# A change to a kernel

A Trainium2 kernel in Tile. Each change is traced through the code before it is run; then its result is given, and at the end why.

## The inputs

The reference program's inputs, by name, type and shape:

~~~text
x: float32 [4, 512, 512]
ctx_1024: float32 [4, 512, 256]
L0_xattn_Wq: float32 [128, 256]
L0_xattn_bq: float32 [128]
L0_xattn_Wk: float32 [128, 256]
L0_xattn_bk: float32 [128]
L0_ffn_ln1_w: float32 [512]
L0_ffn_ln2_w: float32 [512]
L0_ffn_wq: float32 [512, 2048]
L0_ffn_wk: float32 [512, 2048]
L0_ffn_wv: float32 [512, 2048]
L0_ffn_wo: float32 [2048, 512]
L0_ffn_gate_w: float32 [16, 512]
L0_ffn_eg_w: float32 [16, 352, 512]
L0_ffn_eu_w: float32 [16, 352, 512]
L0_ffn_ed_w: float32 [16, 512, 352]
L0_ffn_sg_w: float32 [704, 512]
L0_ffn_su_w: float32 [704, 512]
L0_ffn_sd_w: float32 [512, 704]
~~~

## The kernel

This version passes the check below. Parts that the changes do not touch are left out, as marked.

~~~python
import math
from contextlib import ExitStack
import concourse.bass as bass
import concourse.tile as tile
from concourse import mybir
from concourse.masks import make_identity
from concourse._compat import with_exitstack
F16 = mybir.dt.float16
F32 = mybir.dt.float32
I32 = mybir.dt.int32
U32 = mybir.dt.uint32
AF = mybir.ActivationFunctionType
ALU = mybir.AluOpType
AX = mybir.AxisListType
P = 128
B, S, D = 4, 512, 512
T = B * S
C = D // P
NT = S // P
CC = 256 // P
H, HD = 16, 128
G = 8
HG = H // G
GW = HG * HD
E, K, I = 16, 6, 352
SI = 704
G2 = 2 * I
IP = 3 * P
SR = SI - 5 * P
LB = T // P
CAP = 832
FB = CAP // P
HB = CAP - FB * P
CUTS = (0, FB // 2 * P, CAP)
CW = CAP - CUTS[1]
ON = 60
ROWS = E * T + 1
WS = 256.0
HS = 16.0
VS = 64.0
PS = 4096.0
GS = 8.0
LAG = 1
MLAG = 2
PSC = 1.0 / (HS * WS)
@with_exitstack
def xattn_moe_block_kernel(ctx: ExitStack, tc: tile.TileContext, x, ctxT, wqkx, bqk, ln1, ln2,
                           wqk, wv, wo, gate, ew0, ew1, ed, sgu, sd, out, stop=None):
    nc = tc.nc
    const = ctx.enter_context(tc.tile_pool(name="const", bufs=1))
    hpool = ctx.enter_context(tc.tile_pool(name="hpool", bufs=4))
    dram = ctx.enter_context(tc.tile_pool(name="dram", bufs=1, space=bass.MemoryType.DRAM))
    psum = ctx.enter_context(tc.tile_pool(name="psum", bufs=1, space=bass.MemoryType.PSUM))
    NB = dict(a=3, s=3, w=2)
    def bank(tag, name):
        return psum.tile([P, 512], F32, tag=tag, name=name, bufs=NB[tag])
    pin = tc.keep_in_program_order
    def split(hi, lo, src, scale):
        return (nc.scalar.activation(hi, src, AF.Copy, scale=scale),
                nc.vector.scalar_tensor_tensor(lo, src, scale, hi, ALU.mult, ALU.subtract))
    def split1(hi, lo, src, eng=nc.vector):
        nc.scalar.activation(hi, src, AF.Copy)
        eng.tensor_tensor(lo, src, hi, ALU.subtract)
    def mm3(o, terms, start=True, stop=True, hold=None):
        n = len(terms)
        for j, (lh, ll, rh, rl) in enumerate(terms):
            ins = nc.tensor.matmul(o, lh, rh, start=start and j == 0, stop=False)
            if hold and j == 0:
                after(ins, hold)
            nc.tensor.matmul(o, lh, rl, start=False, stop=False)
            ins = nc.tensor.matmul(o, ll, rh, start=False, stop=stop and j == n - 1)
        return ins
    def flip(o, i):
        return nc.sync.dma_start_transpose(out=o, in_=i)
    def after(ins, first):
        tc.add_manual_dep(ins.ins, first.ins.name,
                          mybir.DependencyInfo(mybir.DependencyClass.NoSync, mybir.DependencyReason.DATA),
                          reason="order on the queue")
    mhalf = const.tile([P, NT], F32, name="mhalf")
    nc.vector.memset(mhalf, -0.5)
    def rsqrt(o, v, eps):
        n = o.shape[1]
        nc.vector.tensor_scalar(o, v, eps, None, ALU.add)
        nc.gpsimd.tensor_tensor(o, o, mhalf[:, :n], ALU.pow)
    ident = const.tile([P, P], F32, name="ident")
    make_identity(nc, ident)
    tri = const.tile([P, P], F32, name="tri")
# ... lines 88 to 90 left out
    causal = const.tile([P, S], F32, name="causal")
    nc.vector.memset(causal, 0.0)
    nc.vector.tensor_scalar(causal[:, S - P:], tri, -1e9, None, ALU.mult)
    su = const.tile([P, P], F16, name="su")
    nc.vector.tensor_copy(su, tri)
    onesm = const.tile([P, P], F16, name="onesm")
    nc.vector.memset(onesm, 1.0)
    ioi = const.tile([P, E], I32, name="ioi")
    nc.gpsimd.iota(ioi, pattern=[[1, E]], base=0, channel_multiplier=0)
    ioe = const.tile([P, E], F32, name="ioe")
    nc.vector.tensor_copy(ioe, ioi)
    kp1 = const.tile([P, K], F32, name="kp1")
    nc.vector.tensor_scalar(kp1, ioe[:, :K], 1.0, None, ALU.add)
    ebase = const.tile([P, E], F32, name="ebase")
    nc.vector.tensor_scalar(ebase, ioe, float(T), 1.0, ALU.mult, ALU.add)
    iopi = const.tile([P, 1], I32, name="iopi")
    nc.gpsimd.iota(iopi, pattern=[[0, 1]], base=0, channel_multiplier=1)
    iop = const.tile([P, 1], F32, name="iop")
    nc.vector.tensor_copy(iop, iopi)
    hid_d = [dram.tile([P, NT, D], F32, name=f"hid_d{b}") for b in range(B)]
    x1_d = [dram.tile([P, NT, D], F32, name=f"x1_d{b}") for b in range(B)]
    wqk_d = [dram.tile([P, 2048], F16, name=f"wqk_d{h}") for h in range(H)]
    wv_d = [dram.tile([P, 8 * GW], F16, name=f"wv_d{g}") for g in range(G)]
    wo_d = [dram.tile([P, 2 * HG * D], F16, name=f"wo_d{g}") for g in range(G)]
    xs_d = dram.tile([ROWS, 2 * D], F16, name="xs_d")
    r_d = [dram.tile([P, NT, D], F32, name=f"r_d{b}") for b in range(B)]
    y_d = dram.tile([E * CAP + 1, D], F32, name="y_d")
    yo_d = dram.tile([ROWS, D], F32, name="yo_d")
    cw = const.tile([P, B * NT, K], F32, name="cw")
    tid = const.tile([P, B * NT, K], F32, name="tid")
    slot = const.tile([P, B * NT, K], F32, name="slot")
    slotu = const.tile([P, B * NT, K], U32, name="slotu")
    macc = const.tile([P, E], F16, name="macc0")
    nc.vector.memset(macc, 0.0)
    scat = []
    zz = {}
    hT = [None] * B
    h2T = [None] * B
    rctx = ctx.enter_context(ExitStack())
    rp = rctx.enter_context(tc.tile_pool(name="rp", bufs=1, reuse_waits="tile"))
    h2ps = {}
    bctx = ctx.enter_context(ExitStack())
    def bpool(name, bufs=2):
        return bctx.enter_context(tc.tile_pool(name=name, bufs=bufs, reuse_waits="tile"))
    actx = ctx.enter_context(ExitStack())
    ap_ = actx.enter_context(tc.tile_pool(name="ap", bufs=1, side="right", reuse_waits="tile"))
    at_ = actx.enter_context(tc.tile_pool(name="at", bufs=2, side="right", reuse_waits="tile"))
    asm = actx.enter_context(tc.tile_pool(name="asm", bufs=4, side="right", reuse_waits="tile"))
    stg = bpool("stg")
    wp = bpool("wp")
    wg = bpool("wg")
    hq = bpool("hq")
    vp = bpool("vp")
    he = bpool("he")
    ht = bpool("ht")
    bsm = bpool("bsm", 5)
    xp = bpool("xp")
    x2p = bpool("x2p", 1)
    def ctx_load(b):
        t = stg.tile([P, 1024], F32, tag="st", name="ct32").rearrange("p (c s) -> p c s", c=CC)
        nc.sync.dma_start(t, ctxT[b])
        return t
    ct0 = ctx_load(0)
    wx32 = at_.tile([P, 2 * CC * P], F32, tag="f", name="wx32")
    nc.sync.dma_start(wx32, wqkx.rearrange("p a c d -> p (a c d)"))
    wxp = ap_.tile([P, 2, 2 * CC * P], F16, name="wxp")
    split(wxp[:, 0], wxp[:, 1], wx32, WS)
    bx = ap_.tile([P, 2], F32, name="bx")
    nc.sync.dma_start(bx, bqk)
    ln1b = ap_.tile([P, D], F32, name="ln1b")
    early_st = {}
    def xattn(b):
        ct32 = ctx_load(b) if b else ct0
        xt = (ap_ if b else x2p).tile([P, NT, D], F32, tag="xt" if b else "x2", name=f"xt{b}")
        nc.sync.dma_start(xt, x[b].rearrange("(t p) d -> p t d", p=P))
        if b == 0:
            nc.sync.dma_start(ln1b, ln1.partition_broadcast(P))
            for nm, src in (("wqk0", wqk[0]), ("wv0", wv[0])):
                t = vp.tile([P, NT, 2, GW], F16, tag="vt", name=f"{nm}_st")
                early_st[nm] = t.rearrange("p t a d -> p (t a d)").bitcast(F32)
                nc.sync.dma_start(early_st[nm], src)
        ctp = ap_.tile([P, 2, CC, S], F16, name="ctp")
        for j, ins in enumerate(split(ctp[:, 0], ctp[:, 1], ct32, HS)):
            if b == 1:
                after(ins, zz["sm", 0][j])
        spare = dict(pm=[(he, "pe3"), (xp, "h2"), (he, "pe3"), (xp, "x1t")],
                     lx=[(wg, "wo")], pn=[(hq, "qk0"), (hq, "qk1")], lh=[(he, "pn3"), (rp, "h2p")])
        spare.update(hu=spare["pm"], qf=spare["pm"], hd=spare["lx"], hh=spare["lh"])
        used = {}
        def tmp(nm, dt):
            n = 1024 if dt is F16 else S
            if b:
                return at_.tile([P, n], dt, tag="h" if dt is F16 else "f", name=nm)
            i = used[nm] = used.get(nm, -1) + 1
            if nm in ("lx", "hd"):
                if i % 2 == 0:
                    used[nm, 0] = wg.tile([P, 1024], F32, tag="wo", name=nm)
                return used[nm, 0][:, i % 2 * S:(i % 2 + 1) * S]
            pool, tag = spare[nm][i % len(spare[nm])]
            return pool.tile([P, n], dt, tag=tag, name=nm, bufs={"h2": 1, "x1t": 1, "h2p": 4}.get(tag))
        def pair(t):
            return t, t[:, :S], t[:, S:]
        lnp, ptp = ((ap_ if b else ht).tile([P, 2 * C, S], F16, tag=nm if b else "pt", name=f"{nm}{b}")
                    for nm in ("lnp", "ptp"))
        rs = asm.tile([P, NT], F32, name="rs4", bufs=2)
        nb = asm.tile([P, NT], F32, name="nb4", bufs=2)
        def stats():
            mv = asm.tile([P, NT, 2], F32, name="mvs", bufs=2)
            for m in range(NT):
                st = asm.tile([P, 6], F32, name="st")
                ins = nc.vector.bn_stats(st, xt[:, m, :])
                if b == 1 and m == 0:
                    after(ins, zz["hh", 0])
                nc.vector.bn_aggr(mv[:, m, :], st)
            zz["rs", b] = nc.vector.tensor_scalar(rs, mv[:, :, 1], 1e-5, 1.0 / (WS * WS), ALU.add, ALU.mult)
            nc.gpsimd.tensor_tensor(rs, rs, mhalf, ALU.pow)
            nc.vector.scalar_tensor_tensor(nb, mv[:, :, 0], -1.0, rs, ALU.mult, ALU.mult)
        def layer_norm(m):
            lx = tmp("lx", F32)
            nc.gpsimd.tensor_scalar(lx, xt[:, m, :], rs[:, m:m + 1], nb[:, m:m + 1], ALU.mult, ALU.add)
            lh, hi, lo = pair(tmp("lh", F16))
            nc.scalar.activation(hi, xt[:, m, :], AF.Identity, bias=nb[:, m:m + 1], scale=rs[:, m:m + 1])
            (nc.gpsimd if b or m > 1 else nc.vector).tensor_tensor(lo, lx, hi, ALU.subtract)
            flip(lnp[:, :, m * P:(m + 1) * P], lh)
        if b == 0:
            stats()
# ... lines 217 to 219 left out
        for a in range(2):
            ps = bank("a", f"xq{b}_{a}")
            w0 = [a * CC * P + c * P for c in range(CC)]
            mm3(ps, [(wxp[:, 0, w0[c]:w0[c] + P], wxp[:, 1, w0[c]:w0[c] + P],
                      ctp[:, 0, c, :], ctp[:, 1, c, :]) for c in range(CC)],
                hold=zz["xm", 0, 3] if b == 1 and a >= 1 else None)
            t = ap_.tile([P, 2, S], F16, name=f"xqk{a}", bufs=2)
            qf = tmp("qf", F32)
            ins = nc.vector.tensor_scalar(qf, ps, PSC, bx[:, a:a + 1], ALU.mult, ALU.add)
            if b == 0:
                after(ins, zz["rs", 0])
            split1(t[:, 0], t[:, 1], qf)
            qk.append(t)
        if b == 0:
            after(nc.vector.tensor_scalar(ln1b, ln1b, HS, None, ALU.mult), zz["rs", 0])
        yield
        for m in range(NT):
            ml = slice(m * P, (m + 1) * P)
            if b:
                if m == 0:
                    stats()
                layer_norm(m)
# ... lines 242 to 244 left out
            nm = asm.tile([P, 1], F32, name="nm")
# ... lines 246 to 249 left out
            sm = asm.tile([P, 1], F32, name="sm")
            nc.scalar.activation(pm, ps, AF.Exp, bias=nm, accum_out=sm)
            rc = asm.tile([P, 1], F32, name="rc")
            nc.vector.reciprocal(rc, sm)
            nc.vector.tensor_scalar(rc, rc, PS, None, ALU.mult)
            pn, hi, lo = pair(tmp("pn", F16))
            zz["sm", b] = split(hi, lo, pm, rc)
            zz["ptp", b] = flip(ptp[:, :, ml], pn)
            yield
        hT[b] = hpool.tile([P, 2 * C, S], F16, tag="hT", name=f"hT{b}")
        for t in range(NT):
            ps = bank("w", f"xm{b}_{t}")
            tl = slice(t * P, (t + 1) * P)
            xv = xt[:, t, :]
            zz["xm", b, t] = mm3(ps, [(lnp[:, c, tl], lnp[:, C + c, tl], ptp[:, c], ptp[:, C + c]) for c in range(C)])
            nc.vector.scalar_tensor_tensor(xv, ps, 1.0 / (WS * PS), xv, ALU.mult, ALU.add)
            q = nc.gpsimd if b else nc.sync
            q.dma_start(x1_d[b][:, t, :], xv)
            st = asm.tile([P, 6], F32, name="st")
            nc.vector.bn_stats(st, xv)
            mv = asm.tile([P, 2], F32, name="mv")
            nc.vector.bn_aggr(mv, st)
            r2 = asm.tile([P, 2], F32, name="r2")
            nc.vector.tensor_scalar(r2[:, 0:1], mv[:, 1:2], 1e-5, None, ALU.add)
            nc.vector.tensor_scalar(r2[:, 1:2], mv[:, 1:2], 1.0 + 1e-6, 1e-11, ALU.mult, ALU.add)
            nc.gpsimd.tensor_tensor(r2, r2, mhalf[:, :2], ALU.pow)
# ... lines 276 to 278 left out
            nb = asm.tile([P, 1], F32, name="nb")
# ... lines 280 to 290 left out
    if stop == "A":
        for b in range(B):
            for _ in xattn(b):
                pass
        return
    bg = [xattn(b) for b in range(B)]
    def step(b, n=1):
        for _ in range(n):
            next(bg[b], None)
    step(0, 99)
    ln2b = const.tile([P, D], F32, name="ln2b")
    nc.sync.dma_start(ln2b, ln2.partition_broadcast(P))
    after(nc.vector.tensor_scalar(ln2b, ln2b, HS, None, ALU.mult), zz["sm", 0][1])
    zrow = xp.tile([1, D], F32, tag="x1t", name="zrow", bufs=1)
    nc.vector.memset(zrow, 0.0)
    nc.gpsimd.dma_start(y_d[0:1, :], zrow)
    nc.gpsimd.dma_start(yo_d[0:1, :], zrow)
    g32 = const.tile([P, C * E], F32, name="g32")
    nc.sync.dma_start(g32, gate)
    gtp = const.tile([P, 2, C, E], F16, name="gtp")
    gtf = gtp.rearrange("p a c e -> p a (c e)")
    for j, ins in enumerate(split(gtf[:, 0], gtf[:, 1], g32, WS)):
        after(ins, zz["sm", 0][j])
    step(1, 1 + 2 * NT)
    shx = {}
    def shared_pool():
        actx.close()
        sp = ctx.enter_context(tc.tile_pool(name="sp", bufs=1, side="right", reuse_waits="tile"))
        shx["p"] = ctx.enter_context(tc.tile_pool(name="ac0", bufs=1, side="right", reuse_waits="tile"))
        shw = shx["w"] = sp.tile([P, 2, C * 2 * SI], F16, name="shw")
        sdw = shx["d"] = sp.tile([P, 2, 6 * D], F16, name="sdw")
        for j in range(0, C * 2 * SI, 1024):
            pieces.append((shw[:, :, j:min(j + 1024, C * 2 * SI)], sgu[:, j:min(j + 1024, C * 2 * SI)]))
        for j in range(0, 6 * D, 1024):
            pieces.append((sdw[:, :, j:j + 1024], sd[:, j:j + 1024]))
    def fetch(b, pool, tag, n, src, scr, nm):
        w = pool.tile([P, 2, n], F16, tag=tag, name=f"{nm}_{b}")
        if b > 0:
            nc.gpsimd.dma_start(w.rearrange("p a n -> p (a n)"), scr)
            return w
        first = nm in early_st
        if first:
            st_ = early_st[nm]
        else:
            st_ = stg.tile([P, 1024], F32, tag="st", name=f"{nm}_st")
            ins = nc.sync.dma_start(st_[:, :n], src)
            if nm == "wqk1":
                after(ins, zz["hT", 0])
        for j, ins in enumerate(split(w[:, 0], w[:, 1], st_[:, :n], WS)):
            if first:
                after(ins, zz["sm", 0][j])
        ins = (nc.sync if nm == "wqk0" else nc.gpsimd).dma_start(scr, w.rearrange("p a n -> p (a n)"))
        if nm != "wqk0":
            zz["pad"] = ins
        if nm == "wqk0":
            after(ins, zz["ptp", 0])
        return w
    pieces = []
    loaded = []
    def shared_weights():
        if loaded:
            dst, st_ = loaded.pop()
            for ins in split(dst[:, 0], dst[:, 1], st_, WS):
                pin(ins)
            if not pieces:
                nc.vector.tensor_copy(dst[SR:, 0, D:], dst[:SR, 1, D:])
        if pieces:
            dst, src = pieces.pop(0)
            n = src.shape[1]
            st_ = stg.tile([P, 1024], F32, tag="st", name="shst")[:, :n]
            pin(nc.gpsimd.dma_start(st_, src))
            loaded.append((dst, st_))
    def scatter(n):
        while scat and n:
            tt, k = scat.pop(0)
            ins = nc.gpsimd.indirect_dma_start(
                out=xs_d, out_offset=bass.IndirectOffsetOnAxis(ap=slotu[:, tt, k:k + 1], axis=0),
                in_=h2ps[tt], in_offset=None)
            tc.declare_no_dep(ins.ins, group="scat", reason="the slots differ")
            tc.add_to_no_dep_group("scat", ins.ins)
            scats.append(ins)
            n -= 1
    scats = []
    def pad_rows(e):
        r = e * T + CAP + 1 - 3 * HB
        dst = xs_d[r:r + 3 * HB, :].rearrange("r d -> (r d)").rearrange("(p a n) -> p a n", p=P, a=2)
        src = causal[:, :S - P].bitcast(F16).unsqueeze(1).to_broadcast([P, 2, 2 * (S - P)])
        after(nc.gpsimd.dma_start(dst, src), zz["pad"])
    def route1(b, x2):
        ms = bsm.tile([P, NT], F32, name="rms")
        for t in range(NT):
            sq = xp.tile([P, D], F16, tag="h2", name="rsq", bufs=1)
            nc.scalar.activation(sq, x2[:, t, :], AF.Square, scale=1.0 / math.sqrt(D),
                                 accum_out=ms[:, t:t + 1])
        rr = bsm.tile([P, NT], F32, name="rrs")
        rsqrt(rr, ms, 1e-6)
        h2T[b] = hpool.tile([P, 2 * C, S], F16, tag="hT", name=f"h2T{b}")
        for t in range(NT):
            tt = b * NT + t
            tl = slice(t * P, (t + 1) * P)
            h2 = xp.tile([P, D], F32, tag="h2", name="h2", bufs=1)
            nc.vector.scalar_tensor_tensor(h2, x2[:, t, :], rr[:, t:t + 1], ln2b, ALU.mult, ALU.mult)
            h2p = h2ps[tt] = rp.tile([P, 2 * D], F16, tag="h2p", name="h2p", bufs=4)
            split1(h2p[:, :D], h2p[:, D:], h2, nc.vector if b == B - 1 else nc.gpsimd)
            zz["flip"] = flip(h2T[b][:, :, tl], h2p)
            x1t = xp.tile([P, D], F32, tag="x1t", name="x1t", bufs=1)
            nc.gpsimd.dma_start(x1t, x1_d[b][:, t, :])
            nc.gpsimd.tensor_tensor(x1t, x1t, x2[:, t, :], ALU.add)
            nc.gpsimd.dma_start(r_d[b][:, t, :], x1t)
    def route2(b):
        lg = bank("s", f"lg{b}")
        for t in range(NT):
            tl = slice(t * P, (t + 1) * P)
            n = 0
            for c in range(C):
                for a in range(2):
                    for e in range(2):
                        nc.tensor.matmul(lg[:, t * E:(t + 1) * E], h2T[b][:, a * C + c, tl], gtp[:, e, c, :],
                                         start=n == 0, stop=n == 15)
                        n += 1
        bs = slice(b * NT, (b + 1) * NT)
        lgv = lg[:, :NT * E].rearrange("p (t e) -> p t e", e=E)
        mx = rp.tile([P, NT], F32, name="gmx", bufs=1)
        nc.vector.tensor_reduce(mx, lgv, AX.X, ALU.max)
        pr = rp.tile([P, NT, E], F32, name="gpr", bufs=1)
        nc.vector.tensor_tensor(pr, lgv, mx.unsqueeze(2).to_broadcast([P, NT, E]), ALU.subtract)
        nc.scalar.activation(pr, pr, AF.Exp, scale=PSC)
        sm = rp.tile([P, NT], F32, name="gsm", bufs=1)
        nc.vector.tensor_reduce(sm, pr, AX.X, ALU.add)
        rc = rp.tile([P, NT], F32, name="grc", bufs=1)
        nc.vector.reciprocal(rc, sm)
        nc.vector.tensor_tensor(pr, pr, rc.unsqueeze(2).to_broadcast([P, NT, E]), ALU.mult)
        v8 = rp.tile([P, NT, 8], F32, name="v8", bufs=1)
        i8 = rp.tile([P, NT, 8], U32, name="i8", bufs=1)
        for t in range(NT):
            nc.vector.max(v8[:, t, :], pr[:, t, :])
            nc.vector.max_index(i8[:, t, :], v8[:, t, :], pr[:, t, :])
        sv = rp.tile([P, NT], F32, name="gsv", bufs=1)
        nc.vector.tensor_reduce(sv, v8[:, :, :K], AX.X, ALU.add)
        rv = rp.tile([P, NT], F32, name="grv", bufs=1)
        nc.vector.reciprocal(rv, sv)
        ix = rp.tile([P, NT, K], F32, name="ix", bufs=1)
        nc.vector.tensor_copy(ix, i8[:, :, :K])
        oh = rp.tile([P, NT * K, E], F32, name="oh", bufs=1)
        nc.vector.tensor_tensor(
            oh, ix.rearrange("p t k -> p (t k)").unsqueeze(2).to_broadcast([P, NT * K, E]),
            ioe.unsqueeze(1).to_broadcast([P, NT * K, E]), ALU.is_equal)
        mf = rp.tile([P, NT, E], F32, name="mf", bufs=1)
        nc.vector.tensor_reduce(mf, oh.rearrange("p (t k) e -> p t e k", k=K), AX.X, ALU.add)
        mm = rp.tile([P, NT, E], F16, name="mm", bufs=1)
        nc.vector.tensor_copy(mm, mf)
        cs = mf
        for sft in (1, 2, 4, 8):
            nx = rp.tile([P, NT, E], F32, name="rcs", bufs=2)
            nc.vector.tensor_copy(nx[:, :, :sft], cs[:, :, :sft])
            nc.gpsimd.tensor_tensor(nx[:, :, sft:], cs[:, :, sft:], cs[:, :, :E - sft], ALU.add)
            cs = nx
        nc.gpsimd.tensor_tensor(cs, cs, mf, ALU.mult)
        nc.gpsimd.tensor_tensor(pr, pr, rv.unsqueeze(2).to_broadcast([P, NT, E]), ALU.mult)
        zz[b] = oh, mm, cs, pr
    def route3(b):
        nonlocal macc
        oh, mm, cs, pr = zz[b]
        bs = slice(b * NT, (b + 1) * NT)
        rk = bank("s", f"rk{b}")
        for t in range(NT):
            o = rk[:, t * E:(t + 1) * E]
            nc.tensor.matmul(o, su, mm[:, t, :], start=True, stop=False)
            nc.tensor.matmul(o, onesm, macc, start=False, stop=True)
            m2 = const.tile([P, E], F16, name=f"macc{b}_{t}")
            nc.gpsimd.tensor_tensor(m2, macc, mm[:, t, :], ALU.add)
            macc = m2
        rb = rp.tile([P, NT, E], F32, name="rb", bufs=1)
        nc.vector.tensor_tensor(rb, rk[:, :NT * E].rearrange("p (t e) -> p t e", e=E),
                                ebase.unsqueeze(1).to_broadcast([P, NT, E]), ALU.add)
        o4 = oh.rearrange("p (t k) e -> p t k e", k=K)
        w4 = rp.tile([P, NT * K, E], F32, name="w4", bufs=1)
        for t in range(NT):
            nc.vector.tensor_tensor(o4[:, t], cs[:, t, :].unsqueeze(1).to_broadcast([P, K, E]),
                                    kp1.unsqueeze(2).to_broadcast([P, K, E]), ALU.is_equal)
        for dst, val in ((slot, rb), (cw, pr)):
            for t in range(NT):
                nc.gpsimd.tensor_tensor(w4[:, t * K:(t + 1) * K, :], o4[:, t],
                                        val[:, t, :].unsqueeze(1).to_broadcast([P, K, E]), ALU.mult)
            nc.vector.tensor_reduce(dst[:, bs, :].rearrange("p t k -> p (t k)"), w4, AX.X, ALU.add)
        nc.gpsimd.tensor_tensor(w4, oh, ioe.unsqueeze(1).to_broadcast([P, NT * K, E]), ALU.mult)
        nc.vector.tensor_reduce(tid[:, bs, :].rearrange("p t k -> p (t k)"), w4, AX.X, ALU.add)
        nc.vector.tensor_copy(slotu[:, bs, :], slot[:, bs, :])
        for t in range(NT):
            for k in range(K):
                scat.append((b * NT + t, k))
    x2s, vts, aos, qks, pts = {}, {}, {}, {}, {}
    def values(b, g):
        hb = hT[b]
        wvt = fetch(b, wg, "wv", C * GW, wv[g], wv_d[g], f"wv{g}").rearrange("p a (c d) -> p a c d", c=C)
        vt = vts[b, g] = vp.tile([P, NT, 2, GW], F16, tag="vt", name="vt")
        for t2 in range(0, NT, 2):
            if t2:
                yield
            ps = bank("a", f"v{b}_{g}_{t2}").rearrange("p (t d) -> p t d", t=2)
            for t in range(t2, t2 + 2):
                tl = slice(t * P, (t + 1) * P)
                mm3(ps[:, t - t2], [(hb[:, c, tl], hb[:, C + c, tl], wvt[:, 0, c], wvt[:, 1, c])
                                    for c in range(C)])
            split(vt[:, t2:t2 + 2, 0], vt[:, t2:t2 + 2, 1], ps, VS * PSC)
    def queries(b, h):
        hb = hT[b]
        wt = fetch(b, wp, "wqk", 1024, wqk[h], wqk_d[h], f"wqk{h}").rearrange("p l (a c d) -> p l a c d", a=2, c=C)
        qk = qks[b, h] = []
        pss = [bank("a", f"qk{b}_{h}_{a}") for a in range(2)]
        w = S // 2 if b == h == 0 else S
        for j in range(0, S, w):
            if j:
                yield
            for a in range(2):
                mm3(pss[a][:, j:j + w], [(wt[:, 0, a, c], wt[:, 1, a, c], hb[:, c, j:j + w], hb[:, C + c, j:j + w])
                                         for c in range(C)])
        for a, ps in enumerate(pss):
            t = hq.tile([P, 2, S], F16, tag=f"qk{a}", name=f"qkt{a}")
            split(t[:, 0], t[:, 1], ps, PSC * (4.0 / math.sqrt(HD) if a == 0 else 0.25))
            qk.append(t)
    def scores(b, h):
        qk = qks[b, h]
        pt = pts[b, h] = ht.tile([P, 2 * NT, S], F16, tag="pt", name="pt")
        for t in range(NT):
            w = (t + 1) * P
            tl = slice(t * P, w)
            if t == 2:
                ps = low
            else:
                ps = bank("s", f"sc{b}_{h}_{t}")
            if t == 0:
                low, ps = ps[:, P:], ps[:, :P]
            nc.tensor.matmul(ps[:, :w], qk[0][:, 0, tl], qk[1][:, 0, :w], start=True, stop=False)
            nc.tensor.matmul(ps[:, :w], qk[0][:, 0, tl], qk[1][:, 1, :w], start=False, stop=False)
            nc.tensor.matmul(ps[:, :w], qk[0][:, 1, tl], qk[1][:, 0, :w], start=False, stop=True)
            nm = bsm.tile([P, 1], F32, name="bnm")
            pe = he.tile([P, w], F32, tag=f"pe{t}", name=f"pe{t}")
            nc.vector.tensor_tensor_reduce(pe, ps[:, :w], causal[:, S - w:], -1.0, 3e38, ALU.add, ALU.min, nm)
            sm = bsm.tile([P, 1], F32, name="bsum")
            nc.scalar.activation(pe, pe, AF.Exp, bias=nm, scale=-1.0, accum_out=sm)
            rc = bsm.tile([P, 1], F32, name="brc")
            nc.vector.reciprocal(rc, sm)
            nc.vector.tensor_scalar(rc, rc, PS, None, ALU.mult)
            pn = he.tile([P, 2 * w], F16, tag=f"pn{t}", name=f"pn{t}")
            pv = pn.rearrange("p (k a q) -> p k a q", a=2, q=P)
            split(pv[:, :, 0], pv[:, :, 1], pe.rearrange("p (k q) -> p k q", q=P), rc)
            flip(pt[:, :2 * (t + 1), tl], pn)
    def attend(b, h):
        g, hh = divmod(h, HG)
        vt, pt = vts[b, g], pts[b, h]
        if hh == 0:
            aos[b, g] = vp.tile([P, HG, 2, S], F16, name="ao")
        ao = aos[b, g]
        pv = bank("w", f"av{b}_{h}")
        hl = slice(hh * HD, (hh + 1) * HD)
        for k in range(NT):
            mm3(pv[:, k * P:], [(vt[:, k, 0, hl], vt[:, k, 1, hl], pt[:, 2 * k, k * P:],
                                 pt[:, 2 * k + 1, k * P:])], start=k == 0, stop=k == NT - 1)
        split(ao[:, hh, 0], ao[:, hh, 1], pv, 1.0 / PS)
    def project(b, g):
        if g == 0:
            x2s[b] = x2p.tile([P, NT, D], F32, tag="x2", name="x2")
            nc.gpsimd.dma_start(x2s[b], hid_d[b])
        ao, x2 = aos[b, g], x2s[b]
        wot = fetch(b, wg, "wo", HG * D, wo[g], wo_d[g], f"wo{g}").rearrange("p a (c d) -> p a c d", c=HG)
        for t in range(NT):
            tl = slice(t * P, (t + 1) * P)
            ps = bank("w", f"wo{b}_{g}_{t}")
            mm3(ps, [(ao[:, j, 0, tl], ao[:, j, 1, tl], wot[:, 0, j], wot[:, 1, j]) for j in range(HG)])
            nc.vector.scalar_tensor_tensor(x2[:, t, :], ps, 1.0 / (VS * WS), x2[:, t, :], ALU.mult, ALU.add)
    accs = {}
    def residual(b):
        if b not in accs:
            pool = hpool if b else shx["p"]
            accs[b] = pool.tile([P, NT, D], F32, tag="hT", name=f"acc{b}")
            nc.sync.dma_start(accs[b], r_d[b])
        return accs[b]
    SH = S // 2
    def gate_up(b, half, hid, tmp):
        shw = shx["w"]
        cl = slice(half * SH, (half + 1) * SH)
        hs = hid().rearrange("p (i a s) -> p i a s", i=6, a=2)
        for ic in range(6):
            R = P if ic < 5 else SR
            def proj(ps, a):
                o0 = ic * 8 * P + a * C * P
                mm3(ps, [(shw[:, 0, o0 + c * P:o0 + (c + 1) * P], shw[:, 1, o0 + c * P:o0 + (c + 1) * P],
                          h2T[b][:, c, cl], h2T[b][:, C + c, cl]) for c in range(C)])
            t = tmp()
            sg, hf = t[:, :SH], t[:, SH:]
            pg = bank("a", f"sg{b}_{half}_{ic}")[:, :SH]
            proj(pg, 0)
            nc.scalar.activation(sg[:R], pg[:R], AF.Silu, scale=PSC)
            if ic < 5:
                pu = bank("w", f"su{b}_{half}_{ic}")[:, :SH]
                proj(pu, 1)
                nc.vector.scalar_tensor_tensor(hf[:R], pu, GS * PSC, sg[:R], ALU.mult, ALU.mult)
            else:
                nc.vector.tensor_scalar(hf[:R], pg[R:2 * R], GS * PSC, None, ALU.mult)
                nc.vector.tensor_tensor(hf[:R], hf[:R], sg[:R], ALU.mult)
            split1(hs[:R, ic, 0], hs[:R, ic, 1], hf[:R])
            if ic == 5:
                nc.scalar.activation(hs[R:2 * R, ic, 0], hf[:R], AF.Copy)
        return hs
    def store(tt, acc):
        nc.sync.dma_start(out[tt // NT, (tt % NT) * P:(tt % NT + 1) * P, :], acc)
# ... lines 598 to 608 left out
            if last:
                store(b * NT + t, acc[:, t])
    def early():
        return (lambda: ht.tile([P, 2 * NT, S], F16, tag="pt", name="hs0").rearrange("p k s -> p (k s)")[:, :12 * SH],
                lambda: stg.tile([P, 1024], F32, tag="st", name="sg0")[:, :2 * SH])
    NH = B * H
    ready = []
    for n in range(NH + LAG + 1):
        if n < NH:
            b, h = divmod(n, H)
            if h == 0:
                for j in range(1, b + 1):
                    step(j, 99)
                if b == B - 1:
                    shared_pool()
            parts = [queries(b, h)]
            if h % HG == 0:
                parts.append(values(b, h // HG))
            if n == 0:
                parts.reverse()
# ... lines 629 to 633 left out
        m = n - LAG
        if n == NH:
            hs0 = [gate_up(0, 0, *early())]
        if n == NH + 1:
            hs0.append(gate_up(0, 1, *early()))
        if ready:
            b, g = ready.pop()
            if g == 1:
                project(b, 0)
            if g:
                project(b, g)
            if g == G - 1:
                route1(b, x2s[b])
                if stop == "B":
                    nc.sync.dma_start(out[b].rearrange("(t p) d -> p t d", p=P), x2s[b])
        if n < NH:
            scores(*divmod(n, H))
        if 0 <= m < NH:
            b, h = divmod(m, H)
            attend(b, h)
            if h % HG == HG - 1:
                ready.append((b, h // HG))
        if m >= H:
            b, h = divmod(m - H, H)
            if h == 3:
                route2(b)
            elif h == 4:
                route3(b)
            scatter(2)
            shared_weights()
        if H // 2 <= n < H // 2 + E:
            pad_rows(n - H // 2)
        if n < NH:
            b, h = divmod(n, H)
            step(min(b + 1, B - 1), 2 if h < 10 else 1)
    if stop == "B":
        return
    for half in range(2):
        shared_down(0, half, hs0[half])
    bctx.close()
    st2 = ctx.enter_context(tc.tile_pool(name="st2", bufs=2, side="right", reuse_waits="tile"))
    def shared_up(b, half):
        return gate_up(b, half, lambda: st2.tile([P, 12 * SH], F16, name="hs"),
                       lambda: st2.tile([P, 2 * SH], F32, name="sgt"))
    def shared(b, half):
        shared_down(b, half, shared_up(b, half))
    route2(B - 1)
    route3(B - 1)
    scatter(B * NT * K)
    for half in range(2):
        shared(1, half)
    rctx.close()
    xin = ctx.enter_context(tc.tile_pool(name="xin", bufs=3, reuse_waits="tile"))
    mw = ctx.enter_context(tc.tile_pool(name="mw", bufs=2, reuse_waits="tile"))
    mp = ctx.enter_context(tc.tile_pool(name="mp", bufs=2, reuse_waits="tile"))
    ms1 = ctx.enter_context(tc.tile_pool(name="ms1", bufs=1, reuse_waits="tile"))
    GA = G2 - HB
    NA = C * GA
    def part(dsts, src, n, first=False):
        st_ = mw.tile([P, IP * 4], F32, tag="est", name="est", bufs=3)
        src(st_[:, :n])
        o = 0
        for hi, lo in dsts:
# ... lines 697 to 704 left out
    def weights(load, first=False):
        wt = mw.tile([P, 2, NA], F16, name="wt")
        wb = mw.tile([P, C, 2, HB], F16, name="wb")
        dt = mw.tile([P, 2, 3 * D], F16, name="dt")
        for j in range(2):
            cl, ca = slice(j * 2, j * 2 + 2), slice(j * 2 * GA, (j + 1) * 2 * GA)
            part([(wt[:, 0, ca], wt[:, 1, ca]), (wb[:, cl, 0], wb[:, cl, 1])],
                 lambda o, j=j: load(o, (ew0, ew1)[j]), 2 * G2, first)
        part([(dt[:, 0], dt[:, 1])], lambda o: load(o, ed), 3 * D, first)
        return wt, wb, dt
    def static_weights(e):
        def load(dst, src):
            nc.sync.dma_start(dst, src[e * P:(e + 1) * P, :])
        return weights(load, e == 0)
    cps = bank("s", "cnt")
    nc.tensor.matmul(cps[:, :E], onesm, macc, start=True, stop=True)
    cnt = ms1.tile([P, E], F32, name="cnt")
    nc.vector.tensor_copy(cnt, cps[:, :E])
    NL = LB - FB
    thr = ms1.tile([P, NL], F32, name="thr")
    nc.vector.tensor_scalar(thr, ioe[:, FB:], float(P), float(CAP), ALU.mult, ALU.max)
    gt = ms1.tile([P, E, NL], F32, name="gt")
    nc.vector.tensor_tensor(gt, cnt.unsqueeze(2).to_broadcast([P, E, NL]),
                            thr.unsqueeze(1).to_broadcast([P, E, NL]), ALU.is_gt)
    mt = ms1.tile([P, E], F32, name="mt")
    nc.vector.tensor_reduce(mt, gt, AX.X, ALU.add)
    cs = mt
    for sft in (1, 2, 4, 8):
        nx = ms1.tile([P, E], F32, name=f"cs{sft}")
# ... lines 734 to 736 left out
    tot = ms1.tile([1, 1], I32, name="tot")
    nc.vector.tensor_copy(tot, cs[0:1, E - 1:E])
    fl = ms1.tile([P, E], F32, name="fl")
    nc.vector.tensor_scalar(fl, cs, iop, None, ALU.is_le)
    ex = ms1.tile([P, 1], F32, name="ex")
    nc.vector.tensor_reduce(ex, fl, AX.X, ALU.add)
    nc.vector.tensor_tensor(fl, fl, mt, ALU.mult)
    eb = ms1.tile([P, 1], F32, name="eb")
    nc.vector.tensor_reduce(eb, fl, AX.X, ALU.add)
    ri = ms1.tile([P, 1], F32, name="ri")
    nc.vector.scalar_tensor_tensor(ri, ex, float(LB), iop, ALU.mult, ALU.add)
    nc.vector.tensor_tensor(ri, ri, eb, ALU.subtract)
    nc.vector.tensor_scalar(ri, ri, float(FB), float(E * LB - 1), ALU.add, ALU.min)
    nc.vector.tensor_scalar(ex, ex, float(E - 1), None, ALU.min)
    def spread(v, base, nm):
        dg = ms1.tile([P, P], F16, tag="dg", name=nm + "d")
        nc.vector.tensor_scalar(dg, ident, v, None, ALU.mult)
        wps = bank("s", nm + "p")
        nc.tensor.matmul(wps[:, :P], onesm, dg, start=True, stop=True)
        wf = ms1.tile([P, P], F32, tag="wf", name=nm + "f")
        nc.vector.tensor_scalar(wf, wps[:, :P], float(P), iop, ALU.mult, ALU.add)
        w = ms1.tile([P, P], U32, name=nm)
        nc.vector.tensor_scalar(w, wf, base, None, ALU.add)
        return w
    wix = spread(ex, 0.0, "wix")
    xix = spread(ri, 1.0, "xix")
    xts = {}
    def rows_in(e, h):
        lo, hi = CUTS[h], CUTS[h + 1]
        t = xts[e, h] = xin.tile([P, 2 * C, hi - lo], F16, tag="xT", name="xT")
        flip(t, xs_d[1 + e * T + lo:1 + e * T + hi, :])
# ... lines 768 to 773 left out
    rk, lt = (ms1.tile([P, B * NT * K], F32, name=nm) for nm in ("rkk", "rlt"))
    yru = ms1.tile([P, B * NT, K], U32, name="yru")
    yrc = ms1.tile([P, B * NT, K], U32, name="yrc")
    nc.vector.scalar_tensor_tensor(rk, tf, -float(T), sf, ALU.mult, ALU.add)
    nc.vector.tensor_scalar(lt, rk, float(CAP + 1), None, ALU.is_lt)
    nc.vector.scalar_tensor_tensor(rk, tf, float(CAP), rk, ALU.mult, ALU.add)
    nc.vector.tensor_tensor(rk, rk, lt, ALU.mult)
# ... lines 781 to 784 left out
    RI = (P, P, I - 2 * P)
    pend = []
    count = [0]
    def gate_up_rows(wt, wb, xT, w, half, tick=lambda: None):
# ... lines 789 to 791 left out
        hT = mp.tile([P, 3, 2 * CW], F16, name="hT_e")
        m = w - half
        def cut(ic, R, hf):
            nc.scalar.activation(hT[:R, ic, :w], hf, AF.Copy)
            nc.vector.tensor_tensor(hT[:R, ic, w + half:2 * w], hf[:, :m], hT[:R, ic, :m], ALU.subtract)
            if half:
                nc.vector.tensor_tensor(hT[:R, ic, w:w + half], hf[:, m:], hT[:R, ic, m:w], ALU.subtract)
        for ic in range(2):
            pg = bank("a", f"g{n}_{ic}")[:, :w]
            pu = bank("w", f"u{n}_{ic}")[:, :w]
            for ps, o in ((pg, 2 * ic * P), (pu, (2 * ic + 1) * P)):
                mm3(ps, [(wt[:, 0, c * GA + o:c * GA + o + P], wt[:, 1, c * GA + o:c * GA + o + P], xh[c], xl[c])
                         for c in range(C)])
            sg = mp.tile([P, CW], F32, name="sg")[:, :w]
            nc.scalar.activation(sg, pg, AF.Silu, scale=PSC)
            hf = mp.tile([P, CW], F32, name="hf")[:, :w]
# ... lines 808 to 811 left out
        pb = bank("w", f"u{n}_2")[:, :w]
        mm3(pa, [(wt[:, 0, c * GA + 4 * P:c * GA + 5 * P], wt[:, 1, c * GA + 4 * P:c * GA + 5 * P], xh[c], xl[c])
                 for c in range(C)])
        for c in range(C):
# ... lines 816 to 818 left out
        M, Q = P // 2, P // 4
        hf = mp.tile([P, CW], F32, name="hf")[:, :w]
        sa = mp.tile([P, CW], F32, name="sg")[:, :w]
        nc.scalar.activation(sa[M:], pa[:M], AF.Silu, scale=PSC)
        nc.vector.scalar_tensor_tensor(hf[:M], pa[M:], GS * PSC, sa[M:], ALU.mult, ALU.mult)
        sb = mp.tile([P, D], F32, tag="sb", name="sb")[:, :w]
# ... lines 825 to 829 left out
        tick()
        return hT
    def down_rows(dt, hT, lo, n, ll, put):
        ps = bank("s", f"y{lo}")
        yt = mp.tile([P, D], F32, name="yt")
# ... lines 835 to 838 left out
        else:
            for ic, R in enumerate(RI):
                for a in range(2):
                    nc.tensor.matmul(ps, hT[:R, ic, lo:lo + 2 * n], dt[:R, a, ic * D:(ic + 1) * D],
                                     start=ic == a == 0, stop=ic == 2 and a == 1)
            y2 = mp.tile([P, D], F32, tag="sb", name="y2")
            nc.scalar.activation(y2[:n], ps[n:], AF.Copy, scale=1.0 / (GS * WS))
            nc.vector.scalar_tensor_tensor(yt[:n], ps[:n], 1.0 / (GS * WS), y2[:n], ALU.mult, ALU.add)
        put(yt[:n])
    def flush(tick=lambda: None):
        while pend:
            down_rows(*pend.pop(0))
            tick()
    def expert(wd, e):
        wt, wb, dt = wd
        def put(r):
            return lambda yt: nc.sync.dma_start(y_d[r:r + yt.shape[0], :], yt)
        for h in range(2):
            w = CUTS[h + 1] - CUTS[h]
            half = w % P
            hT = gate_up_rows(wt, wb, xts.pop((e, h)), w, half, tick)
            flush(tick)
            for lo in range(0, w, P):
                pend.append((dt, hT, lo, min(P, w - lo), w + half + lo, put(1 + e * CAP + CUTS[h] + lo)))
            yield
    def extra(o):
        def load(dst, src):
            nc.gpsimd.indirect_dma_start(out=dst, out_offset=None, in_=src,
                                         in_offset=bass.IndirectOffsetOnAxis(ap=wix[:, o:o + 1], axis=0))
        wt, wb, dt = weights(load)
        xg = mp.tile([P, 2 * D], F16, name="xg", bufs=1)
        nc.gpsimd.indirect_dma_start(out=xg, out_offset=None, in_=xs_d,
                                     in_offset=bass.IndirectOffsetOnAxis(ap=xix[:, o:o + 1], axis=0))
        xT = xin.tile([P, 2 * C, P], F16, tag="xT", name="xTo")
        flip(xT, xg)
        hT = gate_up_rows(wt, wb, xT, P, 0)
        def put(yt):
            nc.gpsimd.indirect_dma_start(out=yo_d, out_offset=bass.IndirectOffsetOnAxis(ap=xix[:, o:o + 1], axis=0),
                                         in_=yt, in_offset=None)
        down_rows(dt, hT, 0, P, P, put)
    gathered = []
# ... lines 880 to 882 left out
    def place():
        i = ring["n"] % ring["w"]
        if i == 0:
            ring["t"] = ring["new"]()
        ring["n"] += 1
        return ring["t"][:, i]
    def lookahead(new, w, keep):
        ring.update(n=0, w=w, new=new, keep=keep)
    def gather():
        k, idx, src, tt = todo.pop(0)
        yg = place()
        nc.gpsimd.indirect_dma_start(out=yg, out_offset=None, in_=src,
                                     in_offset=bass.IndirectOffsetOnAxis(ap=idx[:, tt, k:k + 1], axis=0))
        gathered.append((k, tt, yg))
        add(ring["keep"])
    def add(keep):
        while len(gathered) > keep:
            k, tt, yg = gathered.pop(0)
            acc = residual(tt // NT)[:, tt % NT]
            pin(nc.vector.scalar_tensor_tensor(acc, yg, cw[:, tt, k:k + 1], acc, ALU.mult, ALU.add))
            if k == K - 1 and tt not in late:
                store(tt, acc)
    def gather_all(keep=None):
        while todo:
            gather()
        if keep is not None:
            add(keep)
    def want(k, idx, src, tts=range(B * NT)):
        todo.extend((k, idx, src, tt) for tt in tts)
    def tick():
        left = ring["steps"]
        ring["steps"] = max(left - 1, 1)
        for _ in range(-(-len(todo) // left)):
            gather()
    lookahead(lambda: st2.tile([P, 3, D], F32, tag="hs", name="yg"), 3, 4)
# ... lines 918 to 920 left out
        for h, _ in enumerate(expert(wd, e)):
# ... lines 922 to 930 left out
    lookahead(lambda: xin.tile([P, 3, D], F32, tag="xT", name="yg"), 3, 7)
# ... lines 932 to 948 left out
def _pc(a, n):
    return a.reshape(n, 128, -1).transpose(1, 0, 2)
# ... lines 951 to 981 left out
_OUTS = [((B, S, D), "float32")]
def kernel(**inputs):
# ... lines 984 to 990 left out
    for name, a in host_layout(inputs).items():
        arrays[f"in_{name}_dram"] = a
        args.append(nc.dram_tensor(f"in_{name}_dram", a.shape, _mybir.dt.from_np(a.dtype), kind="ExternalInput").ap())
    for i, (shape, dtype) in enumerate(_OUTS):
        dt = _mybir.dt.from_np(_np.dtype(dtype))
        args.append(nc.dram_tensor(f"out_{i}_dram", shape, dt, kind="ExternalOutput").ap())
# ... lines 997 to 1001 left out
~~~

## The check

Each version is built for the chip and then run in the instruction-level simulator with its race detector on. The run must end, and the outputs must be finite and agree with the reference within bounds. A version can fail by a data race, a semaphore race, a deadlock, NaN or inf, wrong values, a read of memory that it has not written, or a refusal by the build. The simulator fills memory that was never written with NaN and refuses most reads of bytes that still belong to an earlier tile. Tile gives a tile its slot at its first write; tiles of one tag take their slots in the order in which the code first writes them, while other ready work may be reordered; a deadlock over slots is found when the kernel is built.

## Change 1, to the kernel above

~~~diff
--- before.py
+++ after.py
@@ -120,7 +120,7 @@
     tid = const.tile([P, B * NT, K], F32, name="tid")
     slot = const.tile([P, B * NT, K], F32, name="slot")
     slotu = const.tile([P, B * NT, K], U32, name="slotu")
-    macc = const.tile([P, E], F16, name="macc0")
+    macc = const.tile([P, E], F16, tag="macc", name="macc0", bufs=3)
     nc.vector.memset(macc, 0.0)
     scat = []
     zz = {}
@@ -145,7 +145,7 @@
     ht = bpool("ht")
     bsm = bpool("bsm", 5)
     xp = bpool("xp")
-    x2p = bpool("x2p", 1)
+    x2p = bpool("x2p")
     def ctx_load(b):
         t = stg.tile([P, 1024], F32, tag="st", name="ct32").rearrange("p (c s) -> p c s", c=CC)
         nc.sync.dma_start(t, ctxT[b])
@@ -169,7 +169,7 @@
                 t = vp.tile([P, NT, 2, GW], F16, tag="vt", name=f"{nm}_st")
                 early_st[nm] = t.rearrange("p t a d -> p (t a d)").bitcast(F32)
                 nc.sync.dma_start(early_st[nm], src)
-        ctp = ap_.tile([P, 2, CC, S], F16, name="ctp")
+        ctp = ap_.tile([P, 2, CC, S], F16, tag="lnp", name="ctp")
         for j, ins in enumerate(split(ctp[:, 0], ctp[:, 1], ct32, HS)):
             if b == 1:
                 after(ins, zz["sm", 0][j])
@@ -190,8 +190,10 @@
             return pool.tile([P, n], dt, tag=tag, name=nm, bufs={"h2": 1, "x1t": 1, "h2p": 4}.get(tag))
         def pair(t):
             return t, t[:, :S], t[:, S:]
-        lnp, ptp = ((ap_ if b else ht).tile([P, 2 * C, S], F16, tag=nm if b else "pt", name=f"{nm}{b}")
-                    for nm in ("lnp", "ptp"))
+        def wide(nm):
+            return (ap_ if b else ht).tile([P, 2 * C, S], F16, tag=nm if b else "pt", name=f"{nm}{b}")
+        lnp = None if b else wide("lnp")
+        ptp = wide("ptp")
         rs = asm.tile([P, NT], F32, name="rs4", bufs=2)
         nb = asm.tile([P, NT], F32, name="nb4", bufs=2)
         def stats():
@@ -223,7 +225,7 @@
             mm3(ps, [(wxp[:, 0, w0[c]:w0[c] + P], wxp[:, 1, w0[c]:w0[c] + P],
                       ctp[:, 0, c, :], ctp[:, 1, c, :]) for c in range(CC)],
                 hold=zz["xm", 0, 3] if b == 1 and a >= 1 else None)
-            t = ap_.tile([P, 2, S], F16, name=f"xqk{a}", bufs=2)
+            t = ap_.tile([P, 2, S], F16, name=f"xqk{a}")
             qf = tmp("qf", F32)
             ins = nc.vector.tensor_scalar(qf, ps, PSC, bx[:, a:a + 1], ALU.mult, ALU.add)
             if b == 0:
@@ -232,6 +234,7 @@
             qk.append(t)
         if b == 0:
             after(nc.vector.tensor_scalar(ln1b, ln1b, HS, None, ALU.mult), zz["rs", 0])
+        lnp = lnp or wide("lnp")
         yield
         for m in range(NT):
             ml = slice(m * P, (m + 1) * P)
@@ -323,11 +326,17 @@
             pieces.append((shw[:, :, j:min(j + 1024, C * 2 * SI)], sgu[:, j:min(j + 1024, C * 2 * SI)]))
         for j in range(0, 6 * D, 1024):
             pieces.append((sdw[:, :, j:j + 1024], sd[:, j:j + 1024]))
-    def fetch(b, pool, tag, n, src, scr, nm):
+    held, partner, seen = {}, {}, set()
+    def fetch(b, g, pool, tag, n, src, scr, nm):
+        if held.get(nm, (None,))[0] == (b, g):
+            return held.pop(nm)[1]
         w = pool.tile([P, 2, n], F16, tag=tag, name=f"{nm}_{b}")
-        if b > 0:
+        if (b, g) in partner:
+            held[nm] = partner[b, g], w
+        if nm in seen:
             nc.gpsimd.dma_start(w.rearrange("p a n -> p (a n)"), scr)
             return w
+        seen.add(nm)
         first = nm in early_st
         if first:
             st_ = early_st[nm]
@@ -457,7 +466,7 @@
             o = rk[:, t * E:(t + 1) * E]
             nc.tensor.matmul(o, su, mm[:, t, :], start=True, stop=False)
             nc.tensor.matmul(o, onesm, macc, start=False, stop=True)
-            m2 = const.tile([P, E], F16, name=f"macc{b}_{t}")
+            m2 = const.tile([P, E], F16, tag="macc", name=f"macc{b}_{t}", bufs=3)
             nc.gpsimd.tensor_tensor(m2, macc, mm[:, t, :], ALU.add)
             macc = m2
         rb = rp.tile([P, NT, E], F32, name="rb", bufs=1)
@@ -482,7 +491,7 @@
     x2s, vts, aos, qks, pts = {}, {}, {}, {}, {}
     def values(b, g):
         hb = hT[b]
-        wvt = fetch(b, wg, "wv", C * GW, wv[g], wv_d[g], f"wv{g}").rearrange("p a (c d) -> p a c d", c=C)
+        wvt = fetch(b, g, wg, "wv", C * GW, wv[g], wv_d[g], f"wv{g}").rearrange("p a (c d) -> p a c d", c=C)
         vt = vts[b, g] = vp.tile([P, NT, 2, GW], F16, tag="vt", name="vt")
         for t2 in range(0, NT, 2):
             if t2:
@@ -495,7 +504,7 @@
             split(vt[:, t2:t2 + 2, 0], vt[:, t2:t2 + 2, 1], ps, VS * PSC)
     def queries(b, h):
         hb = hT[b]
-        wt = fetch(b, wp, "wqk", 1024, wqk[h], wqk_d[h], f"wqk{h}").rearrange("p l (a c d) -> p l a c d", a=2, c=C)
+        wt = fetch(b, h // HG, wp, "wqk", 1024, wqk[h], wqk_d[h], f"wqk{h}").rearrange("p l (a c d) -> p l a c d", a=2, c=C)
         qk = qks[b, h] = []
         pss = [bank("a", f"qk{b}_{h}_{a}") for a in range(2)]
         w = S // 2 if b == h == 0 else S
@@ -549,11 +558,11 @@
                                  pt[:, 2 * k + 1, k * P:])], start=k == 0, stop=k == NT - 1)
         split(ao[:, hh, 0], ao[:, hh, 1], pv, 1.0 / PS)
     def project(b, g):
-        if g == 0:
+        if b not in x2s:
             x2s[b] = x2p.tile([P, NT, D], F32, tag="x2", name="x2")
             nc.gpsimd.dma_start(x2s[b], hid_d[b])
         ao, x2 = aos[b, g], x2s[b]
-        wot = fetch(b, wg, "wo", HG * D, wo[g], wo_d[g], f"wo{g}").rearrange("p a (c d) -> p a c d", c=HG)
+        wot = fetch(b, g, wg, "wo", HG * D, wo[g], wo_d[g], f"wo{g}").rearrange("p a (c d) -> p a c d", c=HG)
         for t in range(NT):
             tl = slice(t * P, (t + 1) * P)
             ps = bank("w", f"wo{b}_{g}_{t}")
@@ -612,13 +621,23 @@
         return (lambda: ht.tile([P, 2 * NT, S], F16, tag="pt", name="hs0").rearrange("p k s -> p (k s)")[:, :12 * SH],
                 lambda: stg.tile([P, 1024], F32, tag="st", name="sg0")[:, :2 * SH])
     NH = B * H
+    path = [(0, 0), (0, 1)]
+    for b in range(0, B, 2):
+        path += [(b + i, g) for g in range(2, G) for i in range(2)]
+        path += [(b + i, g) for g in range(2) for i in range(1, 3) if b + i < B]
+    partner.update((p, q) for p, q in zip(path, path[1:]) if p[1] == q[1])
+    heads = [(b, g * HG + j) for b, g in path for j in range(HG)]
+    opened = set()
+    left = {b: G for b in range(B)}
+    agenda = {}
     ready = []
+    bring = iter([j for j in range(2, B) for _ in range(5 * NT + 1)])
     for n in range(NH + LAG + 1):
         if n < NH:
-            b, h = divmod(n, H)
-            if h == 0:
-                for j in range(1, b + 1):
-                    step(j, 99)
+            b, h = heads[n]
+            if b not in opened:
+                opened.add(b)
+                step(b, 99)
                 if b == B - 1:
                     shared_pool()
             parts = [queries(b, h)]
@@ -638,34 +657,35 @@
             hs0.append(gate_up(0, 1, *early()))
         if ready:
             b, g = ready.pop()
-            if g == 1:
-                project(b, 0)
-            if g:
-                project(b, g)
-            if g == G - 1:
+            project(b, g)
+            left[b] -= 1
+            if not left[b]:
                 route1(b, x2s[b])
+                agenda[n + 2] = agenda[n + 3] = b
                 if stop == "B":
                     nc.sync.dma_start(out[b].rearrange("(t p) d -> p t d", p=P), x2s[b])
         if n < NH:
-            scores(*divmod(n, H))
+            scores(*heads[n])
         if 0 <= m < NH:
-            b, h = divmod(m, H)
+            b, h = heads[m]
             attend(b, h)
             if h % HG == HG - 1:
                 ready.append((b, h // HG))
-        if m >= H:
-            b, h = divmod(m - H, H)
-            if h == 3:
+        if n in agenda and n < NH:
+            b = agenda[n]
+            if n + 1 in agenda:
                 route2(b)
-            elif h == 4:
+            else:
                 route3(b)
-            scatter(2)
-            shared_weights()
+        scatter(8)
+        shared_weights()
         if H // 2 <= n < H // 2 + E:
             pad_rows(n - H // 2)
-        if n < NH:
-            b, h = divmod(n, H)
-            step(min(b + 1, B - 1), 2 if h < 10 else 1)
+        if n < 6:
+            step(1, 2)
+        else:
+            for j, _ in zip(bring, range(2 - n % 2)):
+                step(j)
     if stop == "B":
         return
     for half in range(2):
~~~

### Trace

1. Hunks in order.
   - `macc`: one `const` tag, 3 slots, [P,16] F16.
   - `x2p`: 1 slot becomes 2 (+8 KiB).
   - `ctp` joins tag `lnp` in `ap_`, which has 1 slot; `lnp` is made after the xq products when b>0.
   - `xqk{a}`: 2 slots become 1.
   - `fetch` gains `g`, `held`, `partner`, `seen`.
   - `route3` uses the `macc` tag, and the three callers pass `g`.
   - `project` opens `x2s[b]` on first use.
   - `path`, `heads`, `opened`, `left`, `agenda` and `bring` replace the `divmod` order. Scatter becomes 8 per trip, and `shared_weights` runs each trip.
   - `step` is driven by `bring` from n=6.

2. Space. `ctp` was 2·2·512·2 = 4096 bytes and is absorbed by `lnp` (8192). Two `xqk` tags lose 2048 each. That is −8192 in `ap_` against +8192 in `x2p`, and `const` shrinks. The two pools lie on different sides, but both are open together, so their sum is unchanged. After `actx.close()`, x2p's +8192 has no such offset; the total cannot be formed from the printed lines.

3. `path`. It is (0,0),(0,1); then (0,2),(1,2)…(0,7),(1,7); (1,0),(2,0),(1,1),(2,1); (2,2),(3,2)…(2,7),(3,7); (3,0),(3,1). That is 2+12+4+12+2 = 32 groups and 64 heads, each once. Batch 1 opens at n=6, batch 2 at n=30, batch 3 at n=38.

4. `held`. For (0,2), `wqk4` and `wqk5` fill both `wp` slots and are kept. (1,2) pops them at n=6 and 7. `wqk6` comes at n=8 and waits for the earlier reads by head (1,4). `wv` and `wo` hold one tile per group out of 2 slots. (2,2) finds the name in `seen` and reads the scratch that batch 0 stored. (1,0) likewise reads scratch and passes the tile to (2,0). Every scratch read follows its write in the code. Closed.

5. `macc`. At each step the new m2 is written while the old `macc` is still read by a matmul. Three slots leave room, and the last tile stays for `cnt`. Batches reach `route3` in order 0, 1, 2, 3. Closed.

6. `agenda`. Batch 0's last group is n=24,25. `attend` of head 25 runs at n=26, project and `route1` at n=27, `route2` at 29 and `route3` at 30 (31 is not a key). Its 24 scatters leave at n=30..32, before `route1(1)` at n=35 needs the four `h2p` slots. Batch 2 projects at n=59 and routes at 61 and 62; its scatters end at n=64, before `route1(3)` at 65. Batch 3's keys 67 and 68 are never met, and the printed `route2(B - 1)`, `route3(B - 1)` serve it. Closed.

7. `x2` slots. The order is xt0, x2_0, x2_1, x2_2, x2_3. x2_2 needs batch 0 finished (n=27) and is opened by the project of (2,0) at n=33. x2_3 needs batch 1 finished (n=35) and comes after n=38. Closed.

8. `bring`. It holds 21 twos, then 21 threes, from `5 * NT + 1`. The loop is `for j, _ in zip(bring, range(2 - n % 2))`. `zip` takes from `bring` first and only then finds the range empty, so each trip discards one item. An even n draws 3 and runs 2; an odd n draws 2 and runs 1.

9. Counting draws: n=6: 3, 7: 5, 8: 8, 9: 10, 10: 13, 11: 15, 12: 18, 13: 20. Steps run for batch 2 are 2, 3, 5, 6, 8, 9, 11, 12. At n=14 item 21 is a two (13th step), item 22 is a three and is run, and item 23 is lost. So `xattn(3)` starts at n=14 after 13 steps of `xattn(2)`.

10. Are 13 steps enough to finish `xattn(2)`? Parts of the generator are left out, including yields. Printed counts give its length: `step(1, 1 + 2 * NT)` is 9 for the front and m loop, then `step(1, 2)` for n<6 adds 12, totalling 21, which `5 * NT + 1` repeats. That gives three yields per t in the last loop, so step 13 stands in t=1. The rest of batch 2 is emitted only by `step(b, 99)` at n=30. This inference would fail only if the t loop had at most one yield each.

11. What does `xattn(3)` touch at its first step? `xt3` takes the single `xt` slot, whose xt2 still has later accesses `xv = xt[:, t, :]` for t=2,3. `ctp3` takes the single `lnp` slot, held by lnp2, still to be read by `xm2_2` and `xm2_3` emitted at n=30. May the scheduler simply put off the write of `ctp3`? Only if nothing needed by those xm products is ordered behind it.

12. Follow the tags. `xq3_0` in bank tag `a` is first written by a matmul that reads `ctp3`. The `queries` tiles of n=15 onward use the same tag `a` and must be first written after it. Their scores feed `attend`, whose `av` tiles use tag `w`; those for heads from n=15 precede `xm2_2` in tag `w`. So `xm2_2` waits for `av`, `av` for `queries`, `queries` for `xq3_0`, that for `ctp3`, and `ctp3` for the release of lnp2, which needs `xm2_2`. The cycle is closed by slots.

13. Does the old placement of `ctp` matter? `xt` alone already links: the `st` tiles of batch 3's `stats()` read xt3 and precede batch 2's remaining `st` tiles in tag `st`. This second cycle appears once the m loop of batch 3 starts, a few trips later.

14. Remaining places. The deferred `lnp` is assigned before the first yield, ahead of every batch>0 `layer_norm`. Nine weight pieces start at n=38 and end by n=47, well before `gate_up` at n=64. `hT` order 0, 1, 2, 3, h2T0 fits four slots if batch 2 moves. `pad_rows` ends at n=23, before the first scatter at n=30. No earlier fault.

15. Forecast: the item lost by `zip` makes batch 3 start before batch 2 ends, and the one-slot tags `lnp` and `xt` then form a cycle that the build should report as a deadlock over slots. The doubt left is the unprinted number of yields in `xattn`.

Verdict before the run: it deadlocks (chance of passing: 10 in 100).

### Result

The version deadlocked.

~~~text
DeadlockException: Deadlock detected!
Tile x1t_5636 (needed by I-5637, InstDMACopy from kernel.py::406) is waiting for a slot of tag 'x1t' (without tag= or offset=, a tile's tag is its name) of pool 'xp' (bufs=1); all of that tag's slots are held by x1t_5626.
Tile xt3_3399 (needed by I-3400, InstDMACopy from kernel.py::165) is waiting for a slot of tag 'xt' of pool 'ap' (bufs=1); all of that tag's slots are held by xt2_1903.
Tile ctp_3401 (needed by I-3402, InstActivation from kernel.py::59) is waiting for a slot of tag 'lnp' of pool 'ap' (bufs=1); all of that tag's slots are held by lnp2_1935.
Tile wqk11_0_3806 (needed by I-3809, InstActivation from kernel.py::59) is waiting for a slot of tag 'wqk' of pool 'wp' (bufs=2); all of that tag's slots are held by wqk10_0_3605, wqk9_0_3050.
Tile wo5_st_4195 (needed by I-4196, InstDMACopy from kernel.py::345) is waiting for a slot of tag 'st' of pool 'stg' (bufs=2); all of that tag's slots are held by ct32_3397, wqk11_st_3807.
If the tiles on a line above must be live at the same time, raise bufs= for their tag or give some of them another tag.
  line 1017, in kernel: with _tile.TileContext(nc, schedule_with_timeline_sim=True) as tc:
~~~

## Trying a fix

Steps 8 to 12 found it: `zip` discards one item of `bring` per trip, so `xattn(3)` starts at n=14. Hence `xt3_3399` waits for `xt2_1903` and `ctp_3401` for `lnp2_1935`; `wqk11_0_3806`, `wo5_st_4195` and `x1t_5636` wait downstream. One repair is to finish batch 2 before batch 3 starts.

~~~diff
--- before.py
+++ after.py
@@ -632,5 +632,5 @@
     agenda = {}
     ready = []
-    bring = iter([j for j in range(2, B) for _ in range(5 * NT + 1)])
+    bring = (j for j in range(2, B) for _ in bg[j])
     for n in range(NH + LAG + 1):
         if n < NH:
@@ -685,6 +685,6 @@
             step(1, 2)
         else:
-            for j, _ in zip(bring, range(2 - n % 2)):
-                step(j)
+            for _ in zip(range(2 - n % 2), bring):
+                pass
     if stop == "B":
         return
~~~

The range is now asked first, so no draw is lost, and `bring` advances `bg[2]` to its end before it touches `bg[3]`, whatever the unprinted yields number. With about 21 yields each, batch 2 ends near n=20 and batch 3 near n=34, before they open at 30 and 38. The one-slot tags then follow batch order. Risks are a second fault behind this one and the 8192 bytes more of `x2p` once `sp` and `ac0` are open. Chance of passing: 80 in 100.

The patched version passed the check.

The run confirms the repair for the check, not on a chip. The patch cures the fault: it changes which generator step each trip emits, so batch 3 starts only after batch 2 ends. No part of the change is given up except the counted list. The patch alters both the order of the arguments and that list, so its pass does not show that the order alone would have been enough: that needs `5 * NT + 1` to be no less than the number of steps in `xattn`, which the printed lines only suggest. "about 21 yields each" was a guess at left-out lines, on which the patch does not depend. The printed lines show no second place to mend.

## Why change 1 failed

The rule is Python's: `zip` draws from its arguments left to right and stops at the first that is empty, so an item already drawn from `bring` is lost. With the bounded range first, the stop comes before the draw.

Before the change, `step(min(b + 1, B - 1), ...)` advanced one batch at a time, and `step(j, 99)` for every j up to b finished the earlier ones before the next was begun. First writes of one tag keep code order, so a later batch begun early can hold back what the earlier one needs.

On a chip. The build stops while the instructions are being ordered, so no program exists and nothing reaches a chip.

The trace in hindsight. The forecast was right, by the real cause. Steps 8 and 9 decided it, and steps 11 and 12 turned the lost item into the slot cycle.

Step 13 is false in "a few trips later": batch 3's second step, which begins its m loop, runs at n=15, the next trip. The patched version has no such second cycle, because `bg[2]` runs to its end first.

Step 10 rested on left-out yields of `xattn`, inferred from `5 * NT + 1`. The slots still held at the deadlock bear out that `xattn(2)` was unfinished. The pass settles step 2's open space total: it fits.

To carry over. When a change paces generators with `zip` over a shared iterator and a bounded range, check which argument is drawn first and count items drawn against items run. Then check whether a generator left unfinished still holds all the slots of a tag that the next one needs.
